# A change to a kernel

A Trainium2 kernel in Tile for eight cores. Each change is traced through the code before it is run; then its result is given, and at the end why.

## The inputs

From the reference program:

~~~python
kernel_name = 'mk_seq_postln_d1_jaxref_r8_a51fd0'
~~~

The reference program's inputs, by name, type and shape, before any split over the cores:

~~~text
L0_attn_x: bfloat16 [4, 1024, 128]
L0_attn_w_aq: bfloat16 [128, 8, 128]
L0_attn_w_ak: bfloat16 [128, 8, 128]
L0_attn_w_av: bfloat16 [128, 8, 128]
L0_attn_w_ao: bfloat16 [8, 128, 128]
L0_ffn_w1_w: bfloat16 [512, 128]
L0_ffn_w1_s: bfloat16 [512]
L0_ffn_w2_w: bfloat16 [512, 128]
L0_ffn_w2_s: bfloat16 [512]
L0_ffn_h1_w: bfloat16 [512, 512]
L0_ffn_h1_s: bfloat16 [512]
L0_ffn_h2_w: bfloat16 [512, 512]
L0_ffn_h2_s: bfloat16 [512]
L0_ffn_w3_w: bfloat16 [128, 512]
L0_ffn_w3_s: bfloat16 [128]
~~~

## The kernel

This version passes the check below.

~~~python
import numpy as np
import ml_dtypes
from contextlib import ExitStack
import concourse.bass as bass
from concourse import mybir
from concourse.libnrt import (
    PhysicalAddress,
    get_dma_mask_from_physical,
    logical_to_physical_core_id,
)
F32 = mybir.dt.float32
BF16 = mybir.dt.bfloat16
ACT = mybir.ActivationFunctionType
ALU = mybir.AluOpType
ENG = mybir.EngineType
NH = 4
T = 1024
EPS = 1e-5
ALL = ("core_a", "core_b", "hbm")
CHUNKS = {"W": (0, 4), "U": (4, 2), "V": (6, 2)}
def input_shard_spec():
    spec = {
        "L0_attn_x": (("core_a", "core_b"), None, None),
        "L0_attn_w_aq": (None, "hbm", None),
        "L0_attn_w_ak": (None, "hbm", None),
        "L0_attn_w_av": (None, "hbm", None),
        "L0_attn_w_ao": ("hbm", None, None),
    }
    for n in ("w1", "w2", "h1", "h2", "w3"):
        spec[f"L0_ffn_{n}_w"] = (ALL, None)
        spec[f"L0_ffn_{n}_s"] = (ALL,)
    return spec
ORDER = """
xp0:P weok:D xe0:A weoq:D rm_q100:P rm_q000:P re_q100:A rm_k001:P re_q000:D rm_k101:P re_k001:A
rm_q001:P rt_q000:D rm_k000:P re_k101:A rm_q101:P rt_k001:D xh:G re_q001:A xp1:P re_q101:A vp:P
rt_q001:D re_k000:A rt_k101:D vpe:A rm_k100:P wsc:D ra_q00:G xe1:A vq:P re_k100:A vqe:D rm_q110:P
rm_q111:P rs_q00:G re_q110:A rm_k110:P rt_k000:D vm5:P re_q111:A vm1:P rt_q110:D ve5:A ra_k00:G vm7:P
rt_q111:D ve1:A rs_k00:D re_k110:A rs_q11:G ra_q11:D ve7:A S_W00:P rt_k100:D S_W02:P rt_q101:D
E_W00:A ra_k10:G rm_k011:P vm0:P rs_k10:D vm3:P ve0:A rt_q100:D rm_q010:P M_W0:G S_W01:P E_W02:A
re_q010:D re_k011:A S_U11:P ve3:D ra_q10:G E_W01:A rm_k010:P rt_k011:D vm6:P vm2:P E_U11:A rt_q010:D
rs_q10:G S_V12:P ve2:D rm_q011:P re_k010:A S_U12:P ve6:D E_V12:A rt_k010:D V_W012:P E_U12:A wp:P
R_W012:D ra_k01:G rt_k110:D S_W10:P re_q011:A N_W012:D S_V11:P we:D E_W10:A rs_k01:G rm_k111:P
V_W010:P rt_q011:D vm4:P re_k111:A M_W1:G V_W000:P E_V11:A ra_q01:D S_W11:P ve4:D V_W002:P wg:G
E_W11:A rs_q01:D S_W12:P R_W002:D R_W010:D N_W010:D E_W12:A S_U02:P N_W002:D rt_k111:D A_W002:G
S_U01:P E_U02:A R_W000:D V_W100:P N_W000:D V_W102:P A_W012:D E_U01:A A_W000:G rs_k11:D S_U00:P
ra_k11:D V_W112:P A_W010:G R_W100:D E_U00:A R_W102:D N_W100:D V_W110:P R_W112:D S_U10:P A_W100:D
N_W102:A M_U0:G N_W112:D S_V02:P E_U10:A A_W102:D V_U000:P R_W110:D A_W112:D E_V02:A M_U1:G N_W110:D
S_V01:P R_U000:D A_W110:D N_U000:D S_V03:P X_W:G E_V01:A A_U000:D V_U010:P E_V03:A S_V00:P R_U010:D
N_U010:D V_U110:P E_V00:A A_U010:D fWin:P R_U110:D M_V0:G S_V13:P N_U110:A fWLb1:D fWLb0:D fWLg1:D
S_V10:P fWLg0:D E_V13:A fWLv:D V_V010:P fWLr:G E_V10:A fWy1:D V_U100:P fWy0:D R_V010:D gtab:A M_V1:G
N_V010:D fWt:P V_V000:P R_U100:D fWyt:D N_U100:D A_U100:G fWa0:P R_V000:D N_V000:D fWa2:P A_U110:G
fWth00:A A_V000:D V_V110:P fWth20:A fWs100:D X_U:G A_V010:G fWs120:D V_V100:P fWs200:D R_V100:D
fUin:P fWs220:D N_V100:A fULb0:D A_V100:G fWh0:P R_V110:D fULg0:D N_V110:A fULv:D fULr:G A_V110:D
fUy0:D X_V:G fUt:P fWg0:A fUyt:D fUa0:P fVin:P fWh1:P fUth00:A fVLb0:D fVLg0:D fUs100:D fVLv:D
fUs200:D fVLr:G fVy0:D fUh0:P fWg1:A fVt:P fWo:P fUg0:A fVyt:D fVa0:P fWz:D fUh1:P fWMb1:D fVth01:A
fWMb0:D fVth00:A fWMg1:D fVs101:D fVs100:D fUg1:A fWMg0:D fVs201:D fWMv:D fVs200:D fUo:P fWMr:G
fVh0:P fUz:D fWfin0:D fVk0:P fWfin1:D fUMb0:D gat0:G fVg00:A fUMg0:D fUMv:D fVg01:A fVh1:P fUMr:G
fVk1:P fUfin0:D fVg10:A fVg11:A fVo:P fVz:D fVMb0:D fVMg0:D fVMv:D fVMr:G fVfin0:D gat1:G
"""
def _tables():
    pos = np.arange(T, dtype=np.float64)
    freq = np.power(10000.0, -np.arange(64, dtype=np.float64) / 64)
    ang = freq[:, None] * pos[None, :]
    cos = np.cos(ang)
    sin = np.sin(ang)
    tab = np.zeros((128, 2, 2, 512), np.float64)
    for half in range(2):
        for row in (0, 64):
            tab[row : row + 64, half, 0] = cos[:, half * 512 : half * 512 + 512]
            tab[row : row + 64, half, 1] = sin[:, half * 512 : half * 512 + 512]
    pair = np.zeros((128, 2, 128))
    for r in range(8):
        for a in range(16):
            pair[r * 16 + a, 0, (r // 2) * 16 + a] = 1
            pair[r * 16 + a, 1, 64 + (r // 2) * 16 + a] = 1
    small = np.concatenate([np.eye(128), pair.reshape(128, 256)], axis=1)
    bf = ml_dtypes.bfloat16
    return np.ascontiguousarray(tab.reshape(128, 2048)).astype(bf), small.astype(bf)
def _score_tiles(q0, nq):
    tiles = []
    cur, width = [], 0
    off = [(J, max(0, J + 1 - q0)) for J in range(q0 + nq - 1)]
    for J, i0 in sorted(off, key=lambda p: p[1]):
        w = (nq - i0) * 128
        for t in tiles:
            if t[1] + w <= 512:
                t[0].append((J, i0, nq - i0, t[1]))
                t[1] += w
                break
        else:
            tiles.append([[(J, i0, nq - i0, 0)], w])
    diag = [(q0 + i, i, 1, i * 128) for i in range(nq)]
    if nq * 128 + tiles[-1][1] <= 512:
        short = tiles.pop()
        tiles.append([diag + [(J, i0, n, c + nq * 128) for J, i0, n, c in short[0]], nq * 128 + short[1]])
    else:
        tiles.append([diag, nq * 128])
    return tiles[-1:] + tiles[:-1]
def kernel(tc, ins, outs):
    nc = tc.nc
    out = outs[0]
    x = ins["L0_attn_x"]
    tab_np, small_np = _tables()
    tab_d = nc.inline_tensor(tab_np, name="rope_tab")
    small_d = nc.inline_tensor(small_np, name="small_tab")
    V, G = nc.vector, nc.gpsimd
    es = ExitStack()
    with es:
        const = es.enter_context(tc.tile_pool(name="const", bufs=1))
        work = es.enter_context(tc.tile_pool(name="work", bufs=2))
        dram = es.enter_context(tc.tile_pool(name="dram", bufs=1, space=bass.MemoryType.DRAM))
        ps_s = es.enter_context(tc.tile_pool(name="ps_s", bufs=2, space=bass.MemoryType.PSUM))
        ps_r = es.enter_context(tc.tile_pool(name="ps_r", bufs=4, space=bass.MemoryType.PSUM))
        rx, snd, fin, gat = {}, {}, {}, {}
        for c, (q0, nq) in CHUNKS.items():
            rx[c] = const.tile([128, nq, 128], BF16, name=f"rx{c}")
            snd[c] = const.tile([128, nq, 128], BF16, name=f"snd{c}")
        for g in range(2):
            fin[g] = const.tile([128, 2, 128], BF16, name=f"fin{g}")
            gat[g] = dram.tile([4, 512, 128], BF16, name=f"gat{g}")
        wmine = const.tile([128, 704], BF16, name="wmine")
        wall = const.tile([128, 8, 704], BF16, name="wall")
        cc = es.enter_context(
            tc.collective(
                replica_groups=[list(range(8))],
                shared_outs=[*(t[:] for t in rx.values()), *(t[:] for t in gat.values()), wall[:]],
                sems=6,
            )
        )
        sem_rx = dict(zip("WUV", cc.sems[0:3]))
        sem_gat = cc.sems[3:5]
        sem_w = cc.sems[5]
        small = const.tile([128, 384], BF16, name="small")
        tab = const.tile([128, 2, 2, 512], BF16, name="tab")
        xn = const.tile([128, 8, 128], BF16, name="xn")
        wq = const.tile([128, 512], BF16, name="wq")
        wk = const.tile([128, 512], BF16, name="wk")
        wv = const.tile([128, 512], BF16, name="wv")
        wo = const.tile([128, 4, 128], BF16, name="wo")
        w12 = const.tile([128, 128], BF16, name="w12")
        h12 = const.tile([128, 512], BF16, name="h12")
        w3n = const.tile([16, 512], BF16, name="w3n")
        s12 = const.tile([128, 1], BF16, name="s12")
        sh12 = const.tile([128, 1], BF16, name="sh12")
        s3 = const.tile([16, 1], BF16, name="s3")
        ident = small[:, 0:128]
        xr = x[0].rearrange("(k p) m -> p k m", p=128)
        col = lambda n: ins[f"L0_ffn_{n}_s"][:].rearrange("(p o) -> p o", o=1)
        nc.sync.dma_start(out=xn[:, 0:4], in_=xr[:, 0:4])
        nc.scalar.dma_start(out=small[:, 0:128], in_=small_d[:, 0:128])
        nc.sync.dma_start(out=wk[:], in_=ins["L0_attn_w_ak"][:].rearrange("m h d -> m (h d)"))
        nc.scalar.dma_start(out=wq[:], in_=ins["L0_attn_w_aq"][:].rearrange("m h d -> m (h d)"))
        nc.sync.dma_start(out=tab[:, 0], in_=tab_d[:, 0:1024])
        nc.sync.dma_start(out=wv[:], in_=ins["L0_attn_w_av"][:].rearrange("m h d -> m (h d)"))
        nc.sync.dma_start(out=wo[:], in_=ins["L0_attn_w_ao"][:].rearrange("h d m -> d h m"))
        nc.sync.dma_start(out=xn[:, 4:8], in_=xr[:, 4:8])
        nc.sync.dma_start(out=tab[:, 1], in_=tab_d[:, 1024:2048])
        nc.sync.dma_start(out=h12[0:64], in_=ins["L0_ffn_h1_w"][:])
        nc.sync.dma_start(out=h12[64:128], in_=ins["L0_ffn_h2_w"][:])
        nc.sync.dma_start(out=w12[0:64], in_=ins["L0_ffn_w1_w"][:])
        nc.sync.dma_start(out=w12[64:128], in_=ins["L0_ffn_w2_w"][:])
        nc.sync.dma_start(out=w3n[:], in_=ins["L0_ffn_w3_w"][:])
        nc.sync.dma_start(out=small[:, 128:384], in_=small_d[:, 128:384])
        warm = const.tile([128, 512], BF16, name="warm")
        V.memset(warm[:], 0.0)
        warm_f = const.tile([128, 1], F32, name="warm_f")
        nc.scalar.activation(out=warm_f[:], in_=warm[:, 0:1], func=ACT.Exp)
        mhalf = const.tile([128, 2, 1], F32, name="mhalf")
        G.memset(mhalf[:], -0.5)
        vp = const.tile([128, 8, 4, 130], BF16, name="vp")
        G.memset(vp[:, :, :, 128:130], 1.0)
        with nc.allow_non_contiguous_dma(reason="small scale vectors"):
            G.dma_start(out=s12[0:64], in_=col("w1"))
            G.dma_start(out=s12[64:128], in_=col("w2"))
            G.dma_start(out=sh12[0:64], in_=col("h1"))
            G.dma_start(out=sh12[64:128], in_=col("h2"))
            G.dma_start(out=s3[:], in_=col("w3"))
        xT = const.tile([128, 1024], BF16, name="xT")
        rot = {
            kind: [const.tile([128, 2, 1024], BF16, name=f"{kind}r{p}") for p in range(2)] for kind in "qk"
        }
        wraw = {"q": wq, "k": wk}
        weo = {kind: const.tile([128, 2, 2, 2, 64], BF16, name=f"weo{kind}") for kind in "kq"}
        wvT = const.tile([128, 512], BF16, name="wvT")
        wvo = const.tile([128, 512], BF16, name="wvo")
        w12s = const.tile([128, 128], BF16, name="w12s")
        h12s = const.tile([128, 512], BF16, name="h12s")
        w3s = const.tile([16, 512], BF16, name="w3s")
        wallv = wall[:].rearrange("p R (j n) -> p n (R j)", j=16)
        acc = {c: const.tile([128, nq, 128], F32, name=f"acc{c}") for c, (q0, nq) in CHUNKS.items()}
        engs = {"D": V, "G": G}
        steps = {}
        def step(name):
            def reg(fn):
                steps[name] = fn
            return reg
        def psum(tag, shape, dt, name):
            return (ps_s if tag == "s" else ps_r).tile(shape, dt, name=name, tag=tag)
        def evac(e, out, in_):
            if e == "A":
                nc.scalar.copy(out=out, in_=in_)
            else:
                engs[e].tensor_copy(out, in_)
        S = {}
        def warmup(n):
            pt = psum("s", [128, 1024], F32, "pwarm")
            for _ in range(n):
                nc.tensor.matmul(pt[:, 0:512], lhsT=warm[:, 0:128], rhs=warm[:], start=True, stop=True)
        xh = const.tile([128, 8, 128], BF16, name="xh")
        @step("xh")
        def _(e):
            if e == "A":
                nc.scalar.activation(out=xh[:], in_=xn[:], func=ACT.Copy, scale=0.5)
            else:
                engs[e].tensor_scalar(out=xh[:], in0=xn[:], scalar1=0.5, scalar2=None, op0=ALU.mult)
        for kind in "kq":
            @step(f"weo{kind}")
            def _(e, kind=kind):
                w5 = wraw[kind][:].rearrange("m (p hh eo d) -> m p eo hh d", p=2, hh=2, eo=2)
                for p in range(2):
                    V.tensor_copy(weo[kind][:, p], w5[:, p])
        for hf in range(2):
            @step(f"xp{hf}")
            def _(e, hf=hf):
                S["xp", hf] = psum("r", [128, 512], BF16, "pt")
                for k in range(4):
                    nc.tensor.transpose(S["xp", hf][:, k * 128 : k * 128 + 128], xn[:, hf * 4 + k, :], ident)
            @step(f"xe{hf}")
            def _(e, hf=hf):
                evac(e, xT[:, hf * 512 : hf * 512 + 512], S["xp", hf][:])
        @step("vp")
        def _(e):
            S["vp"] = psum("r", [128, 512], BF16, "pt")
            for h in range(4):
                nc.tensor.transpose(S["vp"][:, h * 128 : h * 128 + 128], wv[:, h * 128 : h * 128 + 128], ident)
        @step("vpe")
        def _(e):
            evac(e, wvT[:], S["vp"][:])
        @step("vq")
        def _(e):
            S["vq"] = psum("r", [128, 512], F32, "pw")
            for h in range(4):
                sl = slice(h * 128, h * 128 + 128)
                nc.tensor.matmul(S["vq"][:, sl], lhsT=wvT[:, sl], rhs=wo[:, h, :], start=True, stop=True)
        @step("vqe")
        def _(e):
            evac(e, wvo[:], S["vq"][:])
        def rope(kind, p, hf):
            n = f"{kind}{p}{hf}"
            cols = slice(hf * 512, hf * 512 + 512)
            ab = const.tile([128, 2, 512], BF16, name=f"ab{n}")
            L = {}
            for eo in range(2):
                @step(f"rm_{n}{eo}")
                def _(e, eo=eo):
                    L["ps", eo] = psum("r", [128, 512], F32, "pr")
                    nc.tensor.matmul(
                        L["ps", eo][:],
                        lhsT=weo[kind][:, p, eo].rearrange("m a d -> m (a d)"),
                        rhs=xT[:, cols],
                        start=True,
                        stop=True,
                    )
                @step(f"re_{n}{eo}")
                def _(e, eo=eo):
                    evac(e, ab[:, eo, :], L["ps", eo][:])
                @step(f"rt_{n}{eo}")
                def _(e, eo=eo):
                    if "t" not in L:
                        L["t"] = work.tile([128, 2, 2, 512], BF16, name="ropet", bufs=4)
                    V.tensor_tensor(
                        out=L["t"][:, eo],
                        in0=ab[:, eo, :].rearrange("p (o n) -> p o n", o=1).to_broadcast([128, 2, 512]),
                        in1=tab[:, hf],
                        op=ALU.mult,
                    )
            @step(f"rs_{n}")
            def _(e):
                t = L["t"]
                engs[e].tensor_tensor(out=rot[kind][p][:, 0, cols], in0=t[:, 0, 0], in1=t[:, 1, 1], op=ALU.subtract)
            @step(f"ra_{n}")
            def _(e):
                t = L["t"]
                engs[e].tensor_tensor(out=rot[kind][p][:, 1, cols], in0=t[:, 1, 0], in1=t[:, 0, 1], op=ALU.add)
        for kind in "kq":
            for p in range(2):
                for hf in range(2):
                    rope(kind, p, hf)
        for k in range(8):
            @step(f"vm{k}")
            def _(e, k=k):
                S["vm", k] = psum("r", [128, 512], F32, "pvp")
                nc.tensor.matmul(S["vm", k][:], lhsT=xT[:, k * 128 : k * 128 + 128], rhs=wvo[:], start=True, stop=True)
            @step(f"ve{k}")
            def _(e, k=k):
                evac(e, vp[:, k, :, 0:128], S["vm", k][:].rearrange("p (h d) -> p h d", h=4))
        @step("wsc")
        def _(e):
            engs[e].tensor_scalar(out=w12s[:], in0=w12[:], scalar1=s12[:], scalar2=None, op0=ALU.mult)
            for dst, src, sc in ((h12s, h12, sh12), (w3s, w3n, s3)):
                engs[e].tensor_scalar(
                    out=dst[:].rearrange("p (k R j) -> p k R j", k=4, R=8),
                    in0=src[:].rearrange("p (R k j) -> p k R j", k=4, R=8),
                    scalar1=sc[:],
                    scalar2=None,
                    op0=ALU.mult,
                )
        @step("wp")
        def _(e):
            pt = S["wp"] = psum("r", [128, 704], BF16, "ptw")
            nc.tensor.transpose(pt[:, 0:128], w12s[:], ident)
            for k in range(4):
                nc.tensor.transpose(pt[:, 128 + k * 128 : 256 + k * 128], h12s[:, k * 128 : k * 128 + 128], ident)
            for k in range(4):
                nc.tensor.transpose(pt[:, 640 + k * 16 : 656 + k * 16], w3s[:, k * 128 : k * 128 + 128], small[0:16, 0:16])
        @step("we")
        def _(e):
            evac(e, wmine[:].rearrange("p (j n) -> p n j", j=16), S["wp"][:].rearrange("p (n j) -> p n j", j=16))
        @step("wg")
        def _(e):
            inc = cc.remote_dma_broadcast_einops(wall[:], wmine[:], remote_sem=sem_w, repeat="R p n -> S p R n")
            cc.wait_inc(sem_w, inc, acquire=[wall[:]])
        def w_l1(which, c):
            return wallv[:, which * 4 + c, :]
        def w_h(which, k, c):
            return wallv[:, 8 + k * 8 + which * 4 + c, :]
        def w_o(k):
            return wallv[:, 40 + k, :]
        def attn(c, p):
            q0, nq = CHUNKS[c]
            u = f"{c}{p}"
            tiles = _score_tiles(q0, nq)
            P = const.tile([128, len(tiles), 2, 512], BF16, name=f"P{u}")
            qr, kr = rot["q"][p], rot["k"][p]
            where = {}
            for n, (items, width) in enumerate(tiles):
                for J, i0, ni, o in items:
                    for i in range(ni):
                        where[J, i0 + i] = (n, o + i * 128)
                @step(f"S_{u}{n}")
                def _(e, n=n, items=items):
                    ps = S["s", u, n] = psum("s", [128, 2, 512], F32, "ps")
                    for J, i0, ni, o in items:
                        for eo in range(2):
                            for hh in range(2):
                                rows = slice(hh * 64, hh * 64 + 64)
                                qc = (q0 + i0) * 128
                                nc.tensor.matmul(
                                    ps[:, hh, o : o + ni * 128],
                                    lhsT=kr[rows, eo, J * 128 : J * 128 + 128],
                                    rhs=qr[rows, eo, qc : qc + ni * 128],
                                    start=(eo == 0),
                                    stop=(eo == 1),
                                )
                @step(f"E_{u}{n}")
                def _(e, n=n, width=width):
                    nc.scalar.activation(
                        out=P[:, n, :, 0:width], in_=S["s", u, n][:, :, 0:width], func=ACT.Exp, scale=1.0 / 128
                    )
            @step(f"M_{u}")
            def _(e):
                dg = P[:, 0, :, 0 : nq * 128].rearrange("p h (b i) -> p h b i", i=128)
                G.affine_select(
                    out=dg,
                    in_=dg,
                    pattern=[[0, 2], [0, nq], [1, 128]],
                    compare_op=ALU.is_ge,
                    fill=0.0,
                    base=0,
                    channel_multiplier=-1,
                )
            for hh in range(2):
                for i0 in range(0, nq, 2):
                    pvsteps(c, p, hh, i0, P, where)
        def pvsteps(c, p, hh, i0, P, where):
            q0, nq = CHUNKS[c]
            h = 2 * p + hh
            nm = f"{c}{p}{hh}{i0}"
            L = {}
            ac = acc[c][:, i0 : i0 + 2, :]
            @step(f"V_{nm}")
            def _(e):
                pv = L["pv"] = psum("r", [128, 2, 256], F32, "pv")
                for s in range(2):
                    last = q0 + i0 + s
                    for J in range(last + 1):
                        n, o = where[J, i0 + s]
                        nc.tensor.matmul(
                            pv[:, s, 0:129],
                            lhsT=P[:, n, hh, o : o + 128],
                            rhs=vp[:, J, h, 0:129],
                            start=(J == 0),
                            stop=(J == last),
                        )
            @step(f"R_{nm}")
            def _(e):
                L["rinv"] = work.tile([128, 2, 1], F32, name="rinv", bufs=6)
                V.reciprocal(L["rinv"][:], L["pv"][:, :, 128:129])
            @step(f"N_{nm}")
            def _(e):
                pv, rinv = L["pv"], L["rinv"]
                tmp = L["tmp"] = work.tile([128, 2, 128], F32, name="tmp", bufs=8)
                if e == "A":
                    for s in range(2):
                        nc.scalar.activation(
                            out=tmp[:, s, :], in_=pv[:, s, 0:128], func=ACT.Copy, scale=rinv[:, s, :]
                        )
                else:
                    V.tensor_tensor(
                        out=tmp[:], in0=pv[:, :, 0:128], in1=rinv[:].to_broadcast([128, 2, 128]), op=ALU.mult
                    )
            @step(f"A_{nm}")
            def _(e):
                dst = snd[c][:, i0 : i0 + 2, :] if h == 3 else ac
                prev = xh[:, q0 + i0 : q0 + i0 + 2, :] if h == 0 else ac
                engs[e].tensor_tensor(out=dst, in0=prev, in1=L["tmp"][:], op=ALU.add)
        for c in CHUNKS:
            for p in range(2):
                attn(c, p)
            @step(f"X_{c}")
            def _(e, c=c):
                inc = cc.remote_dma_broadcast_einops(
                    rx[c][:], snd[c][:], remote_sem=sem_rx[c], rearrange="R (S a) k m -> S (R a) k m"
                )
                cc.wait_inc(sem_rx[c], inc, acquire=[rx[c][:]])
        @step("gtab")
        def _(e):
            nc.scalar.activation(out=warm_f[:], in_=warm[:, 0:1], func=ACT.Gelu)
        def layernorm(pre, post, src, dst, nt):
            L = {}
            for t in range(nt):
                @step(f"{pre}b{t}")
                def _(e, t=t):
                    st = L["st", t] = work.tile([128, 6], F32, name="st", bufs=4)
                    V.bn_stats(out=st[:], in_=src()[:, t, :])
                @step(f"{pre}g{t}")
                def _(e, t=t):
                    if "mv" not in L:
                        L["mv"] = work.tile([128, 2, 2], F32, name="mv", bufs=6)
                    V.bn_aggr(out=L["mv"][:, t, :], in_=L["st", t][:])
                @step(f"{post}{t}")
                def _(e, t=t):
                    V.tensor_scalar(
                        out=dst()[:, t, :],
                        in0=src()[:, t, :],
                        scalar1=L["mv"][:, t, 0:1],
                        scalar2=L["rs"][:, t, :],
                        op0=ALU.subtract,
                        op1=ALU.mult,
                    )
            @step(f"{pre}v")
            def _(e):
                ve = L["ve"] = work.tile([128, 2, 1], F32, name="ve", bufs=6)
                V.tensor_scalar(out=ve[:, 0:nt], in0=L["mv"][:, 0:nt, 1:2], scalar1=EPS, scalar2=None, op0=ALU.add)
            @step(f"{pre}r")
            def _(e):
                r = L["rs"] = work.tile([128, 2, 1], F32, name="rstd", bufs=6)
                G.tensor_tensor(out=r[:, 0:nt], in0=L["ve"][:, 0:nt], in1=mhalf[:, 0:nt], op=ALU.pow)
        def ffn(c):
            q0, nq = CHUNKS[c]
            nt = nq // 2
            N = nt * 128
            kk = 4 // nt
            parts = 2 if c == "V" else 1
            f = f"f{c}"
            y = const.tile([128, nt, 128], BF16, name=f"y{c}")
            yT = const.tile([128, N], BF16, name=f"yT{c}")
            hs = [const.tile([128, 4, N], BF16, name=f"h{n}{c}") for n in range(3)]
            z = const.tile([128, nt, 128], F32, name=f"z{c}")
            out_t = fin[0][:] if c == "W" else fin[1][:, "UV".index(c) : "UV".index(c) + 1, :]
            L = {}
            @step(f"{f}in")
            def _(e):
                L["p1"] = psum("r", [128, nt, 128], F32, "p1")
                rv = rx[c][:].rearrange("p (t o) m -> p t o m", o=2)
                for o in range(2):
                    nc.tensor.matmul(
                        L["p1"][:], lhsT=small[:, 128 + o * 128 : 256 + o * 128], rhs=rv[:, :, o, :], start=(o == 0), stop=(o == 1)
                    )
            layernorm(f"{f}L", f"{f}y", lambda: L["p1"], lambda: y, nt)
            @step(f"{f}t")
            def _(e):
                L["pt"] = psum("r", [128, N], BF16, "pt")
                for t in range(nt):
                    nc.tensor.transpose(L["pt"][:, t * 128 : t * 128 + 128], y[:, t, :], ident)
            @step(f"{f}yt")
            def _(e):
                evac(e, yT[:], L["pt"][:])
            for k0 in range(0, 4, kk):
                @step(f"{f}a{k0}")
                def _(e, k0=k0):
                    ab = L["ab", k0] = psum("s", [128, 2, kk, N], F32, "pab")
                    w = kk // parts
                    for h in range(parts):
                        for which in range(2):
                            for k in range(h * w, h * w + w):
                                nc.tensor.matmul(ab[:, which, k, :], lhsT=w_l1(which, k0 + k), rhs=yT[:], start=True, stop=True)
                for h in range(parts):
                    w = kk // parts
                    ks = slice(h * w, h * w + w)
                    @step(f"{f}th{k0}{h}")
                    def _(e, k0=k0, h=h, ks=ks, w=w):
                        th = L["th", k0, h] = work.tile([128, w, N], F32, name=f"th{w}")
                        nc.scalar.activation(out=th[:], in_=L["ab", k0][:, 0, ks], func=ACT.Tanh, scale=0.5)
                    @step(f"{f}s1{k0}{h}")
                    def _(e, k0=k0, h=h, ks=ks):
                        th = L["th", k0, h]
                        V.scalar_tensor_tensor(
                            out=th[:], in0=th[:], scalar=1.0, in1=L["ab", k0][:, 0, ks], op0=ALU.add, op1=ALU.mult
                        )
                    @step(f"{f}s2{k0}{h}")
                    def _(e, k0=k0, h=h, ks=ks, w=w):
                        o = k0 + h * w
                        V.scalar_tensor_tensor(
                            out=hs[0][:, o : o + w, :],
                            in0=L["th", k0, h][:],
                            scalar=0.5,
                            in1=L["ab", k0][:, 1, ks],
                            op0=ALU.mult,
                            op1=ALU.mult,
                        )
            def hidden(w, ks, first, last):
                ph = L["ph", w]
                for o in range(4):
                    for k in ks:
                        nc.tensor.matmul(
                            ph[:, o, :], lhsT=w_h(w, k, o), rhs=hs[w][:, k, :], start=first(o, k), stop=last(o, k)
                        )
            for w in range(2):
                @step(f"{f}h{w}")
                def _(e, w=w):
                    L["ph", w] = psum("s", [128, 4, N], F32, "ph")
                    if parts == 1:
                        hidden(w, range(4), lambda o, k: k == 0, lambda o, k: k == 3)
                    else:
                        hidden(w, range(2), lambda o, k: o + k == 0, lambda o, k: False)
                if parts == 1:
                    @step(f"{f}g{w}")
                    def _(e, w=w):
                        nc.scalar.activation(out=hs[w + 1][:], in_=L["ph", w][:], func=ACT.Gelu)
                else:
                    @step(f"{f}k{w}")
                    def _(e, w=w):
                        hidden(w, range(2, 4), lambda o, k: False, lambda o, k: o + k == 6)
                    for h in range(2):
                        @step(f"{f}g{w}{h}")
                        def _(e, w=w, h=h):
                            sl = slice(2 * h, 2 * h + 2)
                            nc.scalar.activation(out=hs[w + 1][:, sl], in_=L["ph", w][:, sl], func=ACT.Gelu)
            @step(f"{f}o")
            def _(e):
                L["po"] = psum("r", [128, nt, 128], F32, "po")
                for t in range(nt):
                    for k in range(4):
                        nc.tensor.matmul(
                            L["po"][:, t, :], lhsT=hs[2][:, k, t * 128 : t * 128 + 128], rhs=w_o(k), start=(k == 0), stop=(k == 3)
                        )
            @step(f"{f}z")
            def _(e):
                V.tensor_tensor(out=z[:], in0=L["po"][:], in1=y[:], op=ALU.add)
            layernorm(f"{f}M", f"{f}fin", lambda: z, lambda: out_t, nt)
        for c in CHUNKS:
            ffn(c)
        def gather(g):
            sem = sem_gat[g]
            for arm in tc.SwitchCoreId([ENG.Pool, ENG.SP]):
                r = arm.logical % 8
                dst_phys = logical_to_physical_core_id(arm.logical - r, arm.node_id_4, trn_type="TRN2")
                pa = PhysicalAddress.from_phys(dst_phys, node_id=arm.node_id_4)
                mask = get_dma_mask_from_physical(arm.pa.phys, dst_phys)
                dv = gat[g][:].rearrange("b (t o c a) m -> c o b a t m", t=2, o=2, c=8, a=16)[r]
                cc.remote_dma(
                    dv, fin[g][:], remote_sem=sem, pid=pa.pnc, routing_id=pa.rid, dma_engine_mask=mask
                )
                if r == 0:
                    total = 0
                    for rr in range(8):
                        sp = logical_to_physical_core_id(arm.logical + rr, arm.node_id_4, trn_type="TRN2")
                        total += bin(get_dma_mask_from_physical(sp, dst_phys)).count("1")
                    cc.wait_inc(sem, total, acquire=[gat[g][:]])
                    ov = out[:, g * 512 : g * 512 + 512, :].rearrange("b (s r) m -> s b (r m)", s=16)
                    iv = gat[g][:].rearrange("b (s r) m -> s b (r m)", s=16)
                    nc.sync.dma_start(out=ov, in_=iv)
        steps["gat0"] = lambda e: gather(0)
        steps["gat1"] = lambda e: gather(1)
        warmup(6)
        with tc.manual_schedule(engines={ENG.PE, ENG.Activation, ENG.DVE, ENG.Pool}):
            for item in ORDER.split():
                name, e = item.rsplit(":", 1)
                steps[name](e)
~~~

## The check

Each version is built for the chip and then run in the instruction-level simulator with its race detector on. The run must end, and the outputs must be finite and agree with the reference within bounds. A version can fail by a data race, a semaphore race, a deadlock, NaN or inf, wrong values, a read of memory that it has not written, or a refusal by the build. The simulator fills memory that was never written with NaN and refuses most reads of bytes that still belong to an earlier tile. Tile gives a tile its slot at its first write; tiles of one tag take their slots in the order in which the code first writes them, while other ready work may be reordered; a deadlock over slots is found when the kernel is built.

## Change 1, to the kernel above

~~~diff
--- before.py
+++ after.py
@@ -16,6 +16,7 @@
 NH = 4
 T = 1024
 EPS = 1e-5
+RMIN, RMAX = 1e-30, 1e26
 ALL = ("core_a", "core_b", "hbm")
 CHUNKS = {"W": (0, 4), "U": (4, 2), "V": (6, 2)}
 def input_shard_spec():
@@ -33,29 +34,31 @@
 ORDER = """
 xp0:P weok:D xe0:A weoq:D rm_q100:P rm_q000:P re_q100:A rm_k001:P re_q000:D rm_k101:P re_k001:A
 rm_q001:P rt_q000:D rm_k000:P re_k101:A rm_q101:P rt_k001:D xh:G re_q001:A xp1:P re_q101:A vp:P
-rt_q001:D re_k000:A rt_k101:D vpe:A rm_k100:P wsc:D ra_q00:G xe1:A vq:P re_k100:A vqe:D rm_q110:P
-rm_q111:P rs_q00:G re_q110:A rm_k110:P rt_k000:D vm5:P re_q111:A vm1:P rt_q110:D ve5:A ra_k00:G vm7:P
-rt_q111:D ve1:A rs_k00:D re_k110:A rs_q11:G ra_q11:D ve7:A S_W00:P rt_k100:D S_W02:P rt_q101:D
-E_W00:A ra_k10:G rm_k011:P vm0:P rs_k10:D vm3:P ve0:A rt_q100:D rm_q010:P M_W0:G S_W01:P E_W02:A
-re_q010:D re_k011:A S_U11:P ve3:D ra_q10:G E_W01:A rm_k010:P rt_k011:D vm6:P vm2:P E_U11:A rt_q010:D
-rs_q10:G S_V12:P ve2:D rm_q011:P re_k010:A S_U12:P ve6:D E_V12:A rt_k010:D V_W012:P E_U12:A wp:P
-R_W012:D ra_k01:G rt_k110:D S_W10:P re_q011:A N_W012:D S_V11:P we:D E_W10:A rs_k01:G rm_k111:P
-V_W010:P rt_q011:D vm4:P re_k111:A M_W1:G V_W000:P E_V11:A ra_q01:D S_W11:P ve4:D V_W002:P wg:G
-E_W11:A rs_q01:D S_W12:P R_W002:D R_W010:D N_W010:D E_W12:A S_U02:P N_W002:D rt_k111:D A_W002:G
-S_U01:P E_U02:A R_W000:D V_W100:P N_W000:D V_W102:P A_W012:D E_U01:A A_W000:G rs_k11:D S_U00:P
-ra_k11:D V_W112:P A_W010:G R_W100:D E_U00:A R_W102:D N_W100:D V_W110:P R_W112:D S_U10:P A_W100:D
-N_W102:A M_U0:G N_W112:D S_V02:P E_U10:A A_W102:D V_U000:P R_W110:D A_W112:D E_V02:A M_U1:G N_W110:D
-S_V01:P R_U000:D A_W110:D N_U000:D S_V03:P X_W:G E_V01:A A_U000:D V_U010:P E_V03:A S_V00:P R_U010:D
-N_U010:D V_U110:P E_V00:A A_U010:D fWin:P R_U110:D M_V0:G S_V13:P N_U110:A fWLb1:D fWLb0:D fWLg1:D
-S_V10:P fWLg0:D E_V13:A fWLv:D V_V010:P fWLr:G E_V10:A fWy1:D V_U100:P fWy0:D R_V010:D gtab:A M_V1:G
-N_V010:D fWt:P V_V000:P R_U100:D fWyt:D N_U100:D A_U100:G fWa0:P R_V000:D N_V000:D fWa2:P A_U110:G
-fWth00:A A_V000:D V_V110:P fWth20:A fWs100:D X_U:G A_V010:G fWs120:D V_V100:P fWs200:D R_V100:D
-fUin:P fWs220:D N_V100:A fULb0:D A_V100:G fWh0:P R_V110:D fULg0:D N_V110:A fULv:D fULr:G A_V110:D
-fUy0:D X_V:G fUt:P fWg0:A fUyt:D fUa0:P fVin:P fWh1:P fUth00:A fVLb0:D fVLg0:D fUs100:D fVLv:D
-fUs200:D fVLr:G fVy0:D fUh0:P fWg1:A fVt:P fWo:P fUg0:A fVyt:D fVa0:P fWz:D fUh1:P fWMb1:D fVth01:A
-fWMb0:D fVth00:A fWMg1:D fVs101:D fVs100:D fUg1:A fWMg0:D fVs201:D fWMv:D fVs200:D fUo:P fWMr:G
-fVh0:P fUz:D fWfin0:D fVk0:P fWfin1:D fUMb0:D gat0:G fVg00:A fUMg0:D fUMv:D fVg01:A fVh1:P fUMr:G
-fVk1:P fUfin0:D fVg10:A fVg11:A fVo:P fVz:D fVMb0:D fVMg0:D fVMv:D fVMr:G fVfin0:D gat1:G
+rt_q001:D re_k000:A rt_k101:D vpe:A rm_k100:P wsc:D ra_q00:G xe1:A vq:P re_k100:A vqe:D
+rm_q110:P rm_q111:P rs_q00:G re_q110:A rm_k110:P rt_k000:D vm5:P re_q111:A vm1:P rt_q110:D ve5:A
+ra_k00:G vm7:P rt_q111:D ve1:A rs_k00:D re_k110:A rs_q11:G ra_q11:D ve7:A S_W00:P rt_k100:D
+S_W02:P rt_q101:D E_W00:A ra_k10:G rm_k011:P vm0:P rs_k10:D vm3:P ve0:A rt_q100:D rm_q010:P
+M_W0:G S_W01:P E_W02:A re_q010:D re_k011:A S_U11:P ve3:D ra_q10:G E_W01:A rm_k010:P rt_k011:D
+vm6:P vm2:P E_U11:A rt_q010:D rs_q10:G S_V12:P ve2:D rm_q011:P re_k010:A S_U12:P ve6:D E_V12:A
+rt_k010:D V_W012:P E_U12:A wp:P R_W012:D ra_k01:G rt_k110:D S_W10:P re_q011:A N_W012:D S_V11:P
+we:D E_W10:A rs_k01:G rm_k111:P V_W010:P rt_q011:D vm4:P re_k111:A M_W1:G V_W000:P E_V11:A
+ra_q01:D S_W11:P ve4:D V_W002:P wg:G E_W11:A rs_q01:D S_W12:P R_W002:D R_W010:D N_W010:D E_W12:A
+S_U02:P N_W002:D rt_k111:D A_W002:G S_U01:P E_U02:A R_W000:D V_W100:P N_W000:D V_W102:P A_W012:D
+E_U01:A A_W000:G rs_k11:D S_U00:P ra_k11:D V_W112:P A_W010:G R_W100:D E_U00:A R_W102:D N_W100:D
+V_W110:P R_W112:D S_U10:P A_W100:D N_W102:A M_U0:G N_W112:D S_V02:P E_U10:A A_W102:D V_U000:P
+R_W110:D A_W112:D E_V02:A M_U1:G N_W110:D S_V01:P R_U000:D A_W110:D N_U000:D S_V03:P X_W:G
+E_V01:A A_U000:D V_U010:P E_V03:A S_V00:P R_U010:D N_U010:D V_U110:P E_V00:A A_U010:D fWin:P
+R_U110:D M_V0:G S_V13:P N_U110:A fWLb1:D fWLb0:D fWLg1:D S_V10:P fWLg0:D E_V13:A fWLv:D V_V010:P
+fWLr:G E_V10:A fWy1:D V_U100:P fWy0:D R_V010:D gtab:A M_V1:G N_V010:D fWt:P V_V000:P R_U100:D
+fWyt:D N_U100:D A_U100:G fWa0:P R_V000:D N_V000:D fWa2:P A_U110:G fWth00:A A_V000:D V_V110:P
+fWth20:A fWs100:D X_U:G A_V010:G fWs120:D V_V100:P fWs200:D R_V100:D fUin:P fWs220:D N_V100:A
+fULb0:D A_V100:G fWh0:P R_V110:D fULg0:D N_V110:A gd0:D gd1:D gdp:P gde:D fULv:D fULr:G A_V110:D
+fUy0:D X_V:G gdx:G fUt:P fWg0:A fUyt:D fUa0:P fVin:P fWh1:P fUth00:A fVLb0:D fVLg0:D fUs100:D
+fVLv:D fUs200:D fVLr:G fVy0:D fUh0:P fWg1:A fVt:P fWo:P fUg0:A fVyt:D fVa0:P fWz:D fUh1:P
+fWMb1:D fVth01:A fWMb0:D fVth00:A fWMg1:D fVs101:D fVs100:D fUg1:A fWMg0:D fVs201:D fWMv:D
+fVs200:D fUo:P fWMr:G fVh0:P fUz:D gds:D fWfin0:D fVk0:P fWfin1:D fUMb0:D gat0:G fVg00:A fUMg0:D
+fUMv:D fVg01:A fVh1:P fUMr:G fVk1:P fUfin0:D fVg10:A fVg11:A fVo:P fVz:D fVMb0:D fVMg0:D fVMv:D
+fVMr:G fVfin0:D gat1:G
 """
 def _tables():
     pos = np.arange(T, dtype=np.float64)
@@ -111,25 +114,29 @@
         dram = es.enter_context(tc.tile_pool(name="dram", bufs=1, space=bass.MemoryType.DRAM))
         ps_s = es.enter_context(tc.tile_pool(name="ps_s", bufs=2, space=bass.MemoryType.PSUM))
         ps_r = es.enter_context(tc.tile_pool(name="ps_r", bufs=4, space=bass.MemoryType.PSUM))
-        rx, snd, fin, gat = {}, {}, {}, {}
+        rx, snd, fin, gat, rx2, gat2 = {}, {}, {}, {}, {}, {}
         for c, (q0, nq) in CHUNKS.items():
             rx[c] = const.tile([128, nq, 128], BF16, name=f"rx{c}")
+            rx2[c] = const.tile([128, nq, 128], BF16, name=f"rx2{c}")
             snd[c] = const.tile([128, nq, 128], BF16, name=f"snd{c}")
         for g in range(2):
             fin[g] = const.tile([128, 2, 128], BF16, name=f"fin{g}")
             gat[g] = dram.tile([4, 512, 128], BF16, name=f"gat{g}")
+            gat2[g] = dram.tile([4, 512, 128], BF16, name=f"gat2{g}")
         wmine = const.tile([128, 704], BF16, name="wmine")
         wall = const.tile([128, 8, 704], BF16, name="wall")
+        fmine = const.tile([1, 2], BF16, name="fmine")
+        fall = const.tile([1, 8, 2], BF16, name="fall")
         cc = es.enter_context(
             tc.collective(
                 replica_groups=[list(range(8))],
-                shared_outs=[*(t[:] for t in rx.values()), *(t[:] for t in gat.values()), wall[:]],
-                sems=6,
+                shared_outs=[t[:] for t in (*rx.values(), *gat.values(), *rx2.values(), *gat2.values(), wall, fall)],
+                sems=12,
             )
         )
         sem_rx = dict(zip("WUV", cc.sems[0:3]))
-        sem_gat = cc.sems[3:5]
-        sem_w = cc.sems[5]
+        sem_gat = list(cc.sems[3:5])
+        sem_w, sem_f = cc.sems[5:7]
         small = const.tile([128, 384], BF16, name="small")
         tab = const.tile([128, 2, 2, 512], BF16, name="tab")
         xn = const.tile([128, 8, 128], BF16, name="xn")
@@ -165,6 +172,9 @@
         V.memset(warm[:], 0.0)
         warm_f = const.tile([128, 1], F32, name="warm_f")
         nc.scalar.activation(out=warm_f[:], in_=warm[:, 0:1], func=ACT.Exp)
+        one_b = const.tile([128, 1], BF16, name="one_b")
+        G.memset(one_b[:], 1.0)
+        G.memset(fmine[:], 0.0)
         mhalf = const.tile([128, 2, 1], F32, name="mhalf")
         G.memset(mhalf[:], -0.5)
         vp = const.tile([128, 8, 4, 130], BF16, name="vp")
@@ -326,6 +336,7 @@
             return wallv[:, 8 + k * 8 + which * 4 + c, :]
         def w_o(k):
             return wallv[:, 40 + k, :]
+        rinvs = const.tile([128, NH, 8, 1], F32, name="rinvs")
         def attn(c, p):
             q0, nq = CHUNKS[c]
             u = f"{c}{p}"
@@ -394,8 +405,9 @@
                         )
             @step(f"R_{nm}")
             def _(e):
-                L["rinv"] = work.tile([128, 2, 1], F32, name="rinv", bufs=6)
-                V.reciprocal(L["rinv"][:], L["pv"][:, :, 128:129])
+                b = q0 + i0
+                L["rinv"] = rinvs[:, h, b : b + 2, :]
+                V.reciprocal(L["rinv"], L["pv"][:, :, 128:129])
             @step(f"N_{nm}")
             def _(e):
                 pv, rinv = L["pv"], L["rinv"]
@@ -407,7 +419,7 @@
                         )
                 else:
                     V.tensor_tensor(
-                        out=tmp[:], in0=pv[:, :, 0:128], in1=rinv[:].to_broadcast([128, 2, 128]), op=ALU.mult
+                        out=tmp[:], in0=pv[:, :, 0:128], in1=rinv.to_broadcast([128, 2, 128]), op=ALU.mult
                     )
             @step(f"A_{nm}")
             def _(e):
@@ -423,6 +435,33 @@
                     rx[c][:], snd[c][:], remote_sem=sem_rx[c], rearrange="R (S a) k m -> S (R a) k m"
                 )
                 cc.wait_inc(sem_rx[c], inc, acquire=[rx[c][:]])
+        @step("gd0")
+        def _(e):
+            r2 = rinvs[:].rearrange("p h b o -> p (h b o)")
+            cl = S["cl"] = const.tile([128, NH * 8], F32, name="cl")
+            V.tensor_scalar(out=cl[:], in0=r2, scalar1=RMIN, scalar2=RMAX, op0=ALU.max, op1=ALU.min)
+        @step("gd1")
+        def _(e):
+            r2 = rinvs[:].rearrange("p h b o -> p (h b o)")
+            S["ne"] = const.tile([128, NH * 8], BF16, name="ne")
+            V.tensor_tensor(out=S["ne"][:], in0=S["cl"][:], in1=r2, op=ALU.not_equal)
+        @step("gdp")
+        def _(e):
+            S["gdp"] = psum("r", [128, 512], F32, "pg")
+            nc.tensor.matmul(S["gdp"][0:1, 0 : NH * 8], lhsT=one_b[:], rhs=S["ne"][:], start=True, stop=True)
+        @step("gde")
+        def _(e):
+            V.tensor_reduce(
+                out=fmine[:, 0:1], in_=S["gdp"][0:1, 0 : NH * 8], axis=mybir.AxisListType.X, op=ALU.max
+            )
+        @step("gdx")
+        def _(e):
+            inc = cc.remote_dma_broadcast_einops(fall[:], fmine[:], remote_sem=sem_f, repeat="R p f -> S p R f")
+            cc.wait_inc(sem_f, inc, acquire=[fall[:]])
+        @step("gds")
+        def _(e):
+            bad = S["bad"] = const.tile([1, 1], mybir.dt.int32, name="bad")
+            V.tensor_reduce(out=bad[:], in_=fall[:, :, 0], axis=mybir.AxisListType.X, op=ALU.max)
         @step("gtab")
         def _(e):
             nc.scalar.activation(out=warm_f[:], in_=warm[:, 0:1], func=ACT.Gelu)
@@ -435,7 +474,7 @@
                     V.bn_stats(out=st[:], in_=src()[:, t, :])
                 @step(f"{pre}g{t}")
                 def _(e, t=t):
-                    if "mv" not in L:
+                    if L.pop("new", True):
                         L["mv"] = work.tile([128, 2, 2], F32, name="mv", bufs=6)
                     V.bn_aggr(out=L["mv"][:, t, :], in_=L["st", t][:])
                 @step(f"{post}{t}")
@@ -451,6 +490,7 @@
             @step(f"{pre}v")
             def _(e):
                 ve = L["ve"] = work.tile([128, 2, 1], F32, name="ve", bufs=6)
+                L["new"] = True
                 V.tensor_scalar(out=ve[:, 0:nt], in0=L["mv"][:, 0:nt, 1:2], scalar1=EPS, scalar2=None, op0=ALU.add)
             @step(f"{pre}r")
             def _(e):
@@ -583,8 +623,89 @@
                     nc.sync.dma_start(out=ov, in_=iv)
         steps["gat0"] = lambda e: gather(0)
         steps["gat1"] = lambda e: gather(1)
+        def redo():
+            for g in range(2):
+                gat[g] = gat2[g]
+            for c in CHUNKS:
+                rx[c] = rx2[c]
+            sem_rx.update(zip("WUV", cc.sems[7:10]))
+            sem_gat[:] = cc.sems[10:12]
+            for c, (q0, nq) in CHUNKS.items():
+                for i in range(nq):
+                    b = q0 + i
+                    w = (b + 1) * 128
+                    for h in range(NH):
+                        p, hh = divmod(h, 2)
+                        rows = slice(hh * 64, hh * 64 + 64)
+                        ps = psum("s", [128, 1024], F32, "psf")
+                        for k0 in range(0, w, 512):
+                            k1 = min(w, k0 + 512)
+                            for eo in range(2):
+                                nc.tensor.matmul(
+                                    ps[:, k0:k1],
+                                    lhsT=rot["q"][p][rows, eo, b * 128 : w],
+                                    rhs=rot["k"][p][rows, eo, k0:k1],
+                                    start=(eo == 0),
+                                    stop=(eo == 1),
+                                )
+                        sc = work.tile([128, 1024], F32, name="sc")
+                        V.tensor_copy(sc[:, 0:w], ps[:, 0:w])
+                        G.affine_select(
+                            out=sc[:, b * 128 : w],
+                            in_=sc[:, b * 128 : w],
+                            pattern=[[-1, 128]],
+                            compare_op=ALU.is_ge,
+                            fill=-1e30,
+                            base=0,
+                            channel_multiplier=1,
+                        )
+                        top = work.tile([128, 2], F32, name="top")
+                        V.tensor_reduce(out=top[:, 0:1], in_=sc[:, 0:w], axis=mybir.AxisListType.X, op=ALU.max)
+                        V.tensor_scalar(out=top[:, 1:2], in0=top[:, 0:1], scalar1=-1.0 / 128, scalar2=None, op0=ALU.mult)
+                        pr = work.tile([128, 1024], BF16, name="pr")
+                        nc.scalar.activation(
+                            out=pr[:, 0:w], in_=sc[:, 0:w], func=ACT.Exp, scale=1.0 / 128, bias=top[:, 1:2]
+                        )
+                        prT = work.tile([128, 1024], BF16, name="prT")
+                        for k0 in range(0, w, 512):
+                            k1 = min(w, k0 + 512)
+                            pt = psum("r", [128, 512], BF16, "ptf")
+                            for k in range(k0, k1, 128):
+                                nc.tensor.transpose(pt[:, k - k0 : k - k0 + 128], pr[:, k : k + 128], ident)
+                            V.tensor_copy(prT[:, k0:k1], pt[:, 0 : k1 - k0])
+                        pv = psum("r", [128, 512], F32, "pvf")
+                        for J in range(b + 1):
+                            nc.tensor.matmul(
+                                pv[:, 0:129],
+                                lhsT=prT[:, J * 128 : J * 128 + 128],
+                                rhs=vp[:, J, h, 0:129],
+                                start=(J == 0),
+                                stop=(J == b),
+                            )
+                        rinv = work.tile([128, 1], F32, name="rinv")
+                        V.reciprocal(rinv[:], pv[:, 128:129])
+                        V.scalar_tensor_tensor(
+                            out=snd[c][:, i, :] if h == 3 else acc[c][:, i, :],
+                            in0=pv[:, 0:128],
+                            scalar=rinv[:],
+                            in1=xh[:, b, :] if h == 0 else acc[c][:, i, :],
+                            op0=ALU.mult,
+                            op1=ALU.add,
+                        )
+            order = [item.rsplit(":", 1) for item in ORDER.split()]
+            for c in CHUNKS:
+                steps[f"X_{c}"]("G")
+            for c in CHUNKS:
+                for name, e in order:
+                    if name.startswith(f"f{c}"):
+                        steps[name](e)
+            for g in range(2):
+                gather(g)
         warmup(6)
         with tc.manual_schedule(engines={ENG.PE, ENG.Activation, ENG.DVE, ENG.Pool}):
             for item in ORDER.split():
                 name, e = item.rsplit(":", 1)
                 steps[name](e)
+            flag = nc.values_load(S["bad"][0:1, 0:1], min_val=0, max_val=128)
+        with tc.If(flag > 0):
+            redo()
~~~

### Trace

1. Hunks, in order.
- `RMIN, RMAX = 1e-30, 1e26`: two constants.
- `ORDER`: re-wrapped; adds `gd0:D gd1:D gdp:P gde:D`, `gdx:G`, `gds:D`.
- Buffers: `rx2`, `gat2`, `fmine` [1,2] and `fall` [1,8,2]; `sems` goes from 6 to 12.
- Constants: `one_b`, memset of `fmine`.
- `rinvs` [128,4,8,1] F32 replaces the work tile `rinv` in `R_`; `N_` drops `[:]`.
- New guard steps: max/min clamp, not_equal, matmul in tag "r", reduce, broadcast on `sem_f`, reduce to int32 `bad`.
- `layernorm`: `if "mv" not in L` becomes `if L.pop("new", True)`; the `v` step sets `L["new"] = True`.
- `redo()`: row-wise softmax fallback, second sends on `cc.sems[7:12]`, FFN and gather again.
- Tail: `values_load` of `bad`, then `tc.If(flag > 0)`.

2. Space. Growth is `rx2` 2048 B, `sc` 2x4096, `pr` 2x2048, `prT` 2x2048, and small tiles. The older large tiles come to about 178,000 B (P 40,960; `ab` 16,384; `rot` 16,384; `ropet` 16,384; `hs` 12,288; `wall` 11,264; `vp` 8,320; `tmp` 8,192; `th` 8,192; the rest small). With growth the sum is near 198,000 B against about 212,992 usable. PSUM is unchanged: two "s" slots of two banks and four "r" slots of one bank make eight. `psf` [128,1024] F32 is 4 KiB, two banks; `pvf` is one bank.

3. Are all bytes of `rinvs` written before `gd0` reads them? `R_` writes `rinvs[:, h, b : b + 2, :]` with `b = q0 + i0`. W gives b=0 and 2 for four heads (R_W000, 010, 100, 110, 002, 012, 102, 112), U gives b=4 and V gives b=6. That is 16 steps of 2 columns, 32 = NH*8. The last, `R_V110:D`, stands before `gd0:D`. The reader waits on the tracked write; covered.

4. Shapes of the `rinv` slice. It is an AP of [128,2,1]; `rinv[:, s, :]` is [128,1] and `rinv.to_broadcast([128, 2, 128])` matches the old form. The slices do not overlap between heads.

5. Guard arithmetic. Clamping a value already between 1e-30 and 1e26 returns it bit for bit in fp32, so `not_equal` gives 0. The matmul has lhsT [128,1], rhs [128,32], output [1,32] F32 in one bank, `start=True`. `gde` has one PSUM input and writes [1,1] into `fmine` in SBUF. Column 1 of `fmine` comes from `G.memset(fmine[:], 0.0)`. The operands are legal for PE and VectorE.

6. Broadcast of the flag. `fmine` [1,2] goes to `fall` [1,8,2] with the same pattern as `wg`, on its own semaphore `cc.sems[6]`. The wait uses the returned `inc` with `acquire=[fall[:]]`, and `gds` reads after that. Every core reduces the same eight flags, so cores agree on the branch. The handling of a one-partition broadcast inside the helper is left out here.

7. `mv` allocation in `layernorm`. Old rule: the first `g` step allocates, the second finds "mv" and reuses it. New rule: `if L.pop("new", True):`. Question: what does the second `g` step see? `L` starts empty. For W, nt=2, the order is `fWLb1 fWLb0 fWLg1 ... fWLg0 ... fWLv`.
- `fWLg1`: "new" absent, pop returns the default True. `L["mv"]` = first tile; `bn_aggr` writes `[:, 1, :]`.
- `fWLg0`: "new" still absent, since only the `v` step sets it. Pop returns True again. `L["mv"]` = second tile; `bn_aggr` writes `[:, 0, :]`.
The expression is True whether the key is present or absent, so nothing ever reuses the tile.

8. Who reads the second tile? `fWLv` runs `V.tensor_scalar(out=ve[:, 0:nt], in0=L["mv"][:, 0:nt, 1:2], ...)` with nt=2, thus `[:, 0, 1]` and `[:, 1, 1]`. Element `[:, 1, 1]` of the second tile has no writer. `fWy1` then uses `L["mv"][:, 1, 0:1]` as its mean, also without a writer. Could the slot hold the first tile's value? Tag "mv" has `bufs=6` and these are its first two allocations, so with six slots the second tile takes a slot that is not the first's. Its t=1 half was never written by anything under this tag. The simulator's fill there is NaN, which would pass through `ve`, the pow, and `y` if the reads were not refused.

9. Other cases of the same line. U and V have nt=1: one `g` step per layernorm, one tile, read only at t=0; these are sound. `fWMg1`, `fWMg0`, `fWMv` repeat the W fault with dict `L` of the second layernorm, feeding `fWfin1`.

10. `redo()`. The mask keeps `p - i >= 0`, key not after query, with queries on partitions; correct. The matmul slices k0:k1 stay in one bank each. `rx`, `gat` and the semaphores are swapped for second copies before the closures rebuild. The branch is not taken for a zero flag, and `min_val=0, max_val=128` covers that value.

11. Builder treatment of `SwitchCoreId` nested in `If`, and of `values_load` inside the manual schedule, is left out of the printed lines; the Trainium skill does not say. No fault is shown there.

12. Weighing. The `mv` fault is certain on every schedule: the first W layernorm reads the t=1 half of a tile in which only t=0 was written. It is met at `fWLv`, before any output and before the branch. NaN in the output would be its consequence, so class E is the near alternative; the cause met first is the read of unwritten memory. The version is forecast to fail with that read.

Verdict before the run: it reads memory that it has not written, or goes out of bounds (chance of passing: 3 in 100).

### Result

The version read memory that it had not written, or went out of bounds.

~~~text
concourse.bass_interp.WorkerFailure: Worker process crashed during simulation: 1 (exit code 1), 2 (exit code 1), 3 (exit code 1), 4 (exit code 1), 5 (exit code 1), 8 (exit code 1)
Worker 1 raised RuntimeError: Attempt to read data for sbuf tensor mv_756 (id: 110) accessed memory that's partially uninitialized
(The other workers' errors are in this exception's `raised`, and on stderr.)
~~~

## Trying a fix

Steps 7 and 8 found this fault. The partially uninitialized sbuf tensor `mv_756` (id 110), reported by Worker 1, is likely the second `mv` tile of a W layernorm. A repair that keeps the change must allocate once per layernorm pass, yet afresh after each `v` step.

~~~diff
--- before.py
+++ after.py
@@ -475,5 +475,5 @@
                 @step(f"{pre}g{t}")
                 def _(e, t=t):
-                    if L.pop("new", True):
+                    if L.pop("new", "mv" not in L):
                         L["mv"] = work.tile([128, 2, 2], F32, name="mv", bufs=6)
                     V.bn_aggr(out=L["mv"][:, t, :], in_=L["st", t][:])
~~~

The first `g` step finds no tile and allocates; the second finds `mv` and reuses it, so both halves are written before `fWLv` and `fWMv`. The `v` step's flag makes `redo()` allocate again, once. Fewer tiles are made, so space and slots get no tighter. The remaining risk is a fault that the crash hid: the one-partition flag broadcast, the flag's load into registers, or the branch with its second set of semaphores. Chance of passing: 86 in 100.

The patched version passed the check.

The pass confirms that one `mv` tile now holds both halves of W's statistics; the patched version was not run on a chip. The patch cures the fault and gives up no part of the change: after each `v` step, the next `g` step still allocates afresh. The one line serves both W layernorms, and the printed code shows no other place to mend. Whether `redo()` was entered is not shown.

## Why change 1 failed

The rule comes from the stated check: unwritten memory may as a rule not be read. So steps that each fill a part must fill the same tile where one later step reads all the parts from it. Before the change `if "mv" not in L` made the second `g` step of a W layernorm reuse the first one's tile.

A chip would be harmed too (not run): the code drops the t=1 statistics and normalises that half of W with whatever the slot holds.

The trace in hindsight. The forecast was right, and steps 7 and 8 decided it; both hold. Step 10 is wrong where it says that the closures rebuild: `redo()` makes no new step closures, and the existing ones look up `rx` and `sem_rx` when they are called. The recounts hold: 16 `R_` steps of two columns fill 32; P takes 40,960 B; PSUM uses eight banks.

Steps 6 and 11 left open the one-partition broadcast, `values_load` in the manual schedule, and the core switch inside `If`. The patched version keeps all three and passes, so the build accepts them. The pass does not test what `redo()` computes unless a run took the branch.

To carry over. When a build-time guard such as `"mv" not in L` becomes a popped flag, evaluate it for the first and second call with the key present and absent, and check that steps filling parts of one tile still share it.
